# A change to a kernel

A Trainium2 kernel in Tile. Each change is traced through the code before it is run; then its result is given, and at the end why.

## The inputs

From the reference program:

~~~python
kernel_name = 'mk_sandwich_d1_jaxref_r8_e9f66d'
~~~

The reference program's inputs, by name, type and shape:

~~~text
L0_attn_x: float32 [1, 2048, 256]
L0_attn_wq_codes: float32 [256, 2048]
L0_attn_wq_scales: float32 [8, 2048]
L0_attn_bq: float32 [2048]
L0_attn_wk_codes: float32 [256, 2048]
L0_attn_wk_scales: float32 [8, 2048]
L0_attn_bk: float32 [2048]
L0_attn_wv_codes: float32 [256, 2048]
L0_attn_wv_scales: float32 [8, 2048]
L0_attn_bv: float32 [2048]
L0_attn_wo_codes: float32 [2048, 256]
L0_attn_wo_scales: float32 [64, 256]
L0_attn_bo: float32 [256]
L0_ffn_Wr: float32 [256, 8]
L0_ffn_Wg: float32 [8, 256, 176]
L0_ffn_Wu: float32 [8, 256, 176]
L0_ffn_Wd: float32 [8, 176, 256]
~~~

## The kernel

This version passes the check below. Parts that the changes do not touch are left out, as marked.

~~~python
from contextlib import ExitStack
import concourse.bass as bass
import concourse.tile as tile
from concourse import bass_isa, mybir
from concourse.masks import make_identity
from concourse._compat import with_exitstack
F32 = mybir.dt.float32
F32R = mybir.dt.float32r
BF = mybir.dt.bfloat16
HP = mybir.dt.float16
I32 = mybir.dt.int32
U32 = mybir.dt.uint32
AF = mybir.ActivationFunctionType
ALU = mybir.AluOpType
AX = mybir.AxisListType
PSUM = bass.MemoryType.PSUM
DRAM = bass.MemoryType.DRAM
S = 2048
D = 256
NH = 16
F = NH * 128
NT = S // 128
E = 8
I = 176
EI = E * I
NCH = EI // 128
EPS = 1e-5
ISQ = 1.0 / 128.0 ** 0.5
XS = 1024.0
PS = 16384.0
NX = 21
@with_exitstack
def sandwich(
    ctx: ExitStack,
# ... lines 35 to 49 left out
    wg: bass.AP,
    wu: bass.AP,
    wd: bass.AP,
    sel8: bass.AP,
    out: bass.AP,
):
    nc = tc.nc
    const = ctx.enter_context(tc.tile_pool(name="const", bufs=1))
    dram = ctx.enter_context(tc.tile_pool(name="dram", bufs=1, space=DRAM))
    ot_d = [dram.tile([128, 2, NH, 2, 256], HP, name=f"ot_d{b}") for b in range(4)]
    nhalf = const.tile([128, 4], F32)
    nc.gpsimd.memset(nhalf, -0.5)
    bT = const.tile([128, 3, NH], F32)
    bqs = const.tile([128, 2, NH], F32)
    sig = const.tile([128, 4, 3], F32)
    ssc = const.tile([128, 2], F32)
    sgv = const.tile([128, 1], F32)
    def rstd_of(mv, n, pool):
        v = pool.tile([128, n], F32, name="ln_v")
        nc.vector.tensor_scalar(v, mv[:, :, 1], EPS, None, ALU.add)
        r = pool.tile([128, n], F32, name="ln_r")
        nc.gpsimd.tensor_tensor(r, v, nhalf[:, :n], ALU.pow)
        return r
    manual = ctx.enter_context(tc.manual_schedule())
    ident = const.tile([128, 128], F32)
    iota8 = const.tile([128, 8], F32)
    one3 = const.tile([3, 128], F32)
    bvT = bT[:, 2]
    bv3 = const.tile([128, NH, 3], BF)
    rst = const.tile([128, 2, E], F32)
    rw = const.tile([128, 2, 2, E], F32R)
    res = const.tile([128, 2, NH], F32)
    def tail_consts(i):
        if i == 0:
            nc.sync.dma_start(out=rst, in_=wr.rearrange("(kc p) e -> p kc e", p=128))
            nc.gpsimd.iota(iota8, [[1, 8]], base=0, channel_multiplier=0,
                           allow_small_or_imprecise_dtypes=True)
        else:
            nc.gpsimd.tensor_copy(bv3[:, :, 0], bvT)
            nc.gpsimd.tensor_tensor(res[:, 0], bvT, bv3[:, :, 0], ALU.subtract)
            nc.gpsimd.tensor_copy(bv3[:, :, 1], res[:, 0])
            nc.gpsimd.tensor_tensor(res[:, 1], res[:, 0], bv3[:, :, 1], ALU.subtract)
            nc.gpsimd.tensor_copy(bv3[:, :, 2], res[:, 1])
            nc.gpsimd.tensor_copy(rw[:, 0], rst)
            nc.gpsimd.tensor_tensor(rw[:, 1], rst, rw[:, 0].bitcast(F32), ALU.subtract)
    small = ctx.enter_context(tc.tile_pool(name="small", bufs=4))
    proj_ctx = ExitStack()
    xpool = proj_ctx.enter_context(tc.tile_pool(name="xT", bufs=1, side="right"))
    xnT = xpool.tile([128, NT, 4, 128], HP)
    wpool = proj_ctx.enter_context(tc.tile_pool(name="w", bufs=2, side="right"))
    stage = proj_ctx.enter_context(tc.tile_pool(name="stage", bufs=1, side="right"))
    W = {}
    raw = {}
    def load_w(p, which, piece):
# ... lines 104 to 107 left out
        }[which]
        cols = bass.ts(p, 256)
        if piece == 0:
            raw[(p, which)] = (
                stage.tile([128, 2, 256], F32, name="st_s"),
                stage.tile([128, 2, 256], F32, name="st_c"),
            )
        sc, cd = raw[(p, which)]
        if piece < 4:
            sv = scales.rearrange("(kc b) n -> b kc n", b=4)
            nc.gpsimd.dma_start(
                out=sc[32 * piece : 32 * piece + 32],
                in_=sv[piece : piece + 1, :, cols].to_broadcast([32, 2, 256]),
            )
        else:
            kc = piece - 4
            nc.gpsimd.dma_start(out=cd[:, kc], in_=codes[bass.ts(kc, 128), cols])
    def weight_steps(h, t):
        if h % 2 == 1:
            v_at, p = 3, (h + 3) // 2
        else:
            v_at, p = None, h // 2 + 1
        if p >= NH // 2:
            return
        if h == 0:
# ... lines 133 to 137 left out
            done = {5: "v", 13: "k"}
        elif v_at is None:
            plan = {i: ("k", (i,)) for i in range(6)}
            plan.update({8 + i: ("q", (i,)) for i in range(6)})
            done = {7: "k", 15: "q"}
        else:
            plan = {v_at + i: ("v", (i,)) for i in range(6)}
            done = {v_at + 7: "v"}
        if h == 1 and t == 1:
            dequant(1, "q")
        if t in plan:
# ... lines 149 to 153 left out
    IX = {"q": 0, "k": 1, "v": 2}
    def scale_s(which):
        f = sig[:, 2, IX[which] : IX[which] + 1]
        ps, sc, cd = raw[(0, which)]
        nc.scalar.activation(sc, ps, AF.Copy, scale=f)
        raw[(0, which)] = (sc, cd)
    def dequant(p, which):
        sc, cd = raw.pop((p, which))
        f = sig[:, 2, IX[which] : IX[which] + 1]
        if p > 0:
            nc.gpsimd.tensor_scalar(sc, sc, f, 1.0, ALU.mult, ALU.mult)
        w = wpool.tile([128, 2, 256], BF, name="w" + which)
        nc.gpsimd.tensor_tensor(w, cd, sc, ALU.mult)
        W[(p, which)] = w
    psA = ctx.enter_context(tc.tile_pool(name="psA", bufs=1, space=PSUM))
    psS = ctx.enter_context(tc.tile_pool(name="psS", bufs=3, space=PSUM))
    def s_pair():
        return psS.tile([128, 2, 512], F32, name="s", tag="s", bufs=3)
    kqv = ctx.enter_context(tc.tile_pool(name="kqv", bufs=2))
    soft_ctx, pt_ctx = ExitStack(), ExitStack()
    K = {}
    Q = {}
    V = {}
    pending = []
    def flush():
        while pending:
            pending.pop(0)()
    def proj_psum(tag):
        if tag == "s":
            return s_pair()[:, 0]
        return psA.tile([128, 512], F32, name="pj", tag=tag)
    KP = {}
    def kq_tile(which, h, b):
        if which == "q":
            return kqv.tile([128, 2, 512], HP, name="qT", bufs=3)
        if b % 2 == 0:
            KP[h] = kqv.tile([128, 2, 2, 512], HP, name="kT", tag="x", bufs=NX)
        return KP[h][:, b % 2]
    def proj_qk(which, h, b, tag="pj", wide=None):
        w = W[(h // 2, which)]
        bias = bqs[:, IX[which], h : h + 1]
        ps = proj_psum(tag)
        col = bass.ts(h % 2, 128)
        n = 0
        for kc in range(2):
            for hl in range(2):
                nc.tensor.matmul(
                    ps, w[:, kc, col], xnT[:, 4 * b : 4 * b + 4, hl * 2 + kc, :],
                    start=(n == 0), stop=(n == 3),
                )
                n += 1
        t = kq_tile(which, h, b)
        if wide is None:
            nc.scalar.activation(t[:, 0, :], ps, AF.Identity, bias=bias)
            pending.append(lambda: nc.vector.scalar_tensor_tensor(
                t[:, 1, :], ps, bias, t[:, 0, :], ALU.add, ALU.subtract
            ))
        else:
            t32 = wide.tile([128, 512], F32, name="t32")
            nc.scalar.activation(t32, ps, AF.Identity, bias=bias)
            nc.gpsimd.tensor_copy(t[:, 0, :], t32)
            nc.gpsimd.tensor_tensor(t[:, 1, :], t32, t[:, 0, :], ALU.subtract)
        (Q if which == "q" else K)[(h, b)] = t
    def proj_v(p, t0, n, tag="pj", wide=None):
        w = W[(p, "v")]
        ps = proj_psum(tag)
        for j in range(n):
            i = 0
            for kc in range(2):
                for hl in range(2):
                    nc.tensor.matmul(
                        ps[:, bass.ts(j, 256)], xnT[:, t0 + j, hl * 2 + kc, :],
                        w[:, kc, :], start=(i == 0), stop=(i == 3),
                    )
                    i += 1
        if t0 % 4 == 0:
            V[(p, t0 // 4)] = kqv.tile([128, 2, 4, 256], HP, name="v", tag="x", bufs=NX)
        v = V[(p, t0 // 4)]
        sl = slice(t0 % 4, t0 % 4 + n)
        psv = ps[:, : n * 256].rearrange("p (t d) -> p t d", d=256)
        if wide is None:
            nc.scalar.copy(v[:, 0, sl, :], psv)
            pending.append(lambda: nc.vector.tensor_tensor(
                v[:, 1, sl, :], psv, v[:, 0, sl, :], ALU.subtract
            ))
        else:
            t32 = wide.tile([128, 512], F32, name="t32")[:, : n * 256].rearrange(
                "p (t d) -> p t d", d=256
            )
            nc.scalar.copy(t32, psv)
            nc.gpsimd.tensor_copy(v[:, 0, sl, :], t32)
            nc.gpsimd.tensor_tensor(v[:, 1, sl, :], t32, v[:, 0, sl, :], ALU.subtract)
# ... lines 246 to 249 left out
    with tc.tile_pool(name="start", bufs=4) as st:
        xv = x.rearrange("b (c p t) d -> p (b c) t d", p=128, t=4)
        xts = [st.tile([128, 4, D], F32, name="xt") for c in range(4)]
        s8 = st.tile([8, 2, 128], F32, bufs=1)
        smax = st.tile([128, 3, 128], F32, bufs=1)
        b48 = st.tile([48, 128], F32, bufs=1)
        sc8 = st.tile([8, 3, 256], F32, bufs=1)
# ... lines 257 to 270 left out
        ):
            nc.gpsimd.dma_start(out=sc8[:, i], in_=scales[:, 0:256])
            cd = st.tile([128, 2, 256], F32, name="cd0", bufs=3)
# ... lines 274 to 277 left out
        for q in range(4):
            hs = slice(4 * q, 4 * q + 4)
            wc = kqv.tile([128, 4, D], F32, name="woc", tag="x", bufs=NX)
            nc.sync.dma_start(out=wc, in_=co[:, hs])
            ws = kqv.tile([128, 4, D], F32, name="wos", tag="x", bufs=NX)
# ... lines 283 to 290 left out
        def scale_bcast(which, ps):
            i, cd = cds[which]
            for kc in range(2):
                nc.tensor.matmul(
                    ps[:, bass.ts(kc, 256)], s8[:, kc], sc8[:, i], start=True, stop=True
                )
            sc = st.tile([128, 2, 256], F32, name="sc0", bufs=3)
            raw[(0, which)] = (ps.rearrange("p (k n) -> p k n", k=2), sc, cd)
        sm = st.tile([128, 8], F32, bufs=1)
        t3 = st.tile([3, 6], F32, bufs=1)
        sgp = {}
        def sig_bias():
            ps = psA.tile([128, 512], F32, name="bps", tag="pj")
            nc.tensor.transpose(ps[:, :48], b48, ident[:48, :48])
            sgp["b"] = ps
        def sig_local():
            ps = sgp["b"][:, :48].rearrange("p (i h) -> p i h", i=3)
            nc.vector.tensor_reduce(
                sm[:, 3:5], ps[:, 0:2], AX.X, ALU.max, apply_absolute_value=True
            )
            nc.vector.scalar_tensor_tensor(
                sm[:, 0:2], sm[:, 3:5], 1.0 / XS, sm[:, 0:2], ALU.mult, ALU.max
            )
            nc.vector.tensor_copy(bT, ps)
        def sig_rows():
            ps = psA.tile([128, 512], F32, name="smt", tag="pj")
            nc.tensor.transpose(ps[:3, :128], sm[:, 0:3], ident)
            sgp["t"] = ps
        def sig_pow():
            nc.vector.tensor_reduce(t3[:, 0:1], sgp["t"][:3, :128], AX.X, ALU.max)
            nc.vector.tensor_scalar(t3[:, 1:2], t3[:, 0:1], 1e-30, None, ALU.max)
            nc.vector.tensor_scalar(
                t3.bitcast(I32)[:, 2:3], t3.bitcast(I32)[:, 1:2], 0x7F800000, None,
                ALU.bitwise_and,
            )
            nc.vector.tensor_scalar(t3[:, 3:6], ident[:3, :3], t3[:, 2:3], None, ALU.mult)
            ps = psA.tile([128, 512], F32, name="sgb", tag="pj")
            nc.tensor.matmul(ps[:, :3], one3, t3[:, 3:6], start=True, stop=True)
            sgp["s"] = ps
        def sig_all():
            nc.vector.tensor_scalar(sig[:, 0], sgp["s"][:, :3], 0.125, None, ALU.mult)
            nc.vector.reciprocal(sig[:, 1], sig[:, 0])
            nc.vector.tensor_scalar(sig[:, 2], sig[:, 1], 1.0 / XS, None, ALU.mult)
        def sig_rest():
            for i in range(2):
                nc.vector.tensor_scalar(
                    bqs[:, i], bT[:, i], sig[:, 1, i : i + 1], None, ALU.mult
                )
            nc.vector.scalar_tensor_tensor(
                ssc[:, 0:1], sig[:, 0, 0:1], ISQ, sig[:, 0, 1:2], ALU.mult, ALU.mult
            )
            nc.vector.tensor_scalar(ssc[:, 1:2], ssc[:, 0:1], -1.0, None, ALU.mult)
        mvs, rs, nbs, xns, xps = {}, {}, {}, {}, {}
        def ln0_stats(c, between=None):
            mvs[c] = st.tile([128, 4, 2], F32, name="mv")
            bs = st.tile([128, 4, 6], F32, name="bs")
# ... lines 347 to 352 left out
            v = st.tile([128, 4], F32, name="v0")
# ... lines 354 to 356 left out
            rs[c] = st.tile([128, 4], F32, name="r0")
            nc.gpsimd.tensor_tensor(rs[c], v, nhalf, ALU.pow)
        def ln0_nb(c):
            nbs[c] = st.tile([128, 4], F32, name="nb0")
            nc.vector.scalar_tensor_tensor(
                nbs[c], mvs[c][:, :, 0], -1.0, rs[c], ALU.mult, ALU.mult
            )
        def ln0_norm(c, eng):
            xns[c] = st.tile([128, 4, D], F32, name="xn", bufs=4)
            for t in range(4):
                r = rs[c][:, t : t + 1]
                if eng is nc.scalar:
# ... lines 369 to 371 left out
                    )
                else:
                    eng.tensor_scalar(
                        xns[c][:, t, :], xts[c][:, t, :], mvs[c][:, t, 0:1], r,
                        ALU.subtract, ALU.mult,
                    )
        def ln0_tr(c):
            xps[c] = s_pair()
            for t in range(4):
                for kc in range(2):
                    nc.tensor.transpose(
                        xps[c][:, kc, bass.ts(t, 128)], xns[c][:, t, bass.ts(kc, 128)], ident
                    )
        def xn_part(c, hl):
            return xnT[:, 4 * c : 4 * c + 4, 2 * hl : 2 * hl + 2, :].rearrange(
                "p t k q -> p k t q"
            )
        def ln0_high(c):
            nc.scalar.copy(
                xn_part(c, 0), xps[c].rearrange("p k (t q) -> p k t q", q=128)
            )
        def ln0_low(c):
            nc.vector.tensor_tensor(
                xn_part(c, 1), xps[c].rearrange("p k (t q) -> p k t q", q=128),
                xn_part(c, 0), ALU.subtract,
            )
# ... lines 398 to 412 left out
        scale_bcast("v", psA.tile([128, 512], F32, name="scv", tag="pv"))
# ... lines 414 to 435 left out
        dequant(0, "v")
        proj_qk("q", 0, 0, "pv")
        flush()
        ln0_low(3)
        proj_qk("k", 0, 1, "s")
        flush()
        proj_qk("k", 0, 2)
        proj_qk("k", 0, 3, "pv")
        flush()
    pt = pt_ctx.enter_context(tc.tile_pool(name="pt", bufs=2, reuse_waits="tile"))
    soft = soft_ctx.enter_context(tc.tile_pool(name="soft", bufs=2, reuse_waits="tile"))
    PT, PTL = {}, {}
    def scores_half(h, t, half, m):
        q = Q[(h, t // 4)]
        qc = bass.ts(t % 4, 128)
        s = s_pair()
        for j in range(2):
            k = K[(h, 2 * half + j)]
            nc.tensor.matmul(s[:, j, :], q[:, 0, qc], k[:, 0, :], start=True, stop=False)
            nc.tensor.matmul(s[:, j, :], q[:, 0, qc], k[:, 1, :], start=False, stop=False)
        for j in range(2):
            k = K[(h, 2 * half + j)]
            nc.tensor.matmul(s[:, j, :], q[:, 1, qc], k[:, 0, :], start=False, stop=True)
        nc.vector.tensor_reduce(m[:, half : half + 1], s, AX.XY, ALU.max)
        return s
    def negmax(m):
        nc.vector.tensor_scalar(
            m[:, 2:3], m[:, 0:1], m[:, 1:2], ssc[:, 1:2], ALU.max, ALU.mult
        )
    def softmax(pair, m):
        p = soft.tile([128, S], F32, name="p")
        for i, s in enumerate(pair):
            nc.scalar.activation(
                p[:, bass.ts(i, 1024)], s,
                AF.Exp, bias=m[:, 2:3], scale=ssc[:, 0:1], accum_out=m[:, 3 + i : 4 + i],
            )
        return p
    def recip(m):
        nc.vector.tensor_scalar(
            m[:, 5:6], m[:, 3:4], m[:, 4:5], 1.0 / PS, ALU.add, ALU.mult
        )
        nc.vector.reciprocal(m[:, 6:7], m[:, 5:6])
    def high_part(h, t, m, p):
        ph = kqv.tile([128, S], HP, name="ph", tag="x", bufs=NX)
        nc.scalar.activation(ph, p, AF.Copy, scale=m[:, 6:7])
        if t % 4 == 0:
            PT[(h, t // 4)] = pt.tile([128, 4, 16, 128], HP, name="pth")
        nc.sync.dma_start_transpose(
            out=PT[(h, t // 4)][:, t % 4], in_=ph
        )
        return ph
    LOW = {}
    def low_half(half, h, t, m, p, ph):
        if half == 0:
            LOW[(h, t)] = kqv.tile([128, S], HP, name="pl", tag="x", bufs=NX)
        pl = LOW[(h, t)]
        cs = bass.ts(half, 1024)
        nc.vector.scalar_tensor_tensor(
            pl[:, cs], p[:, cs], m[:, 6:7], ph[:, cs], ALU.mult, ALU.subtract
        )
        if half == 1:
            if t % 4 == 0:
                PTL[(h, t // 4)] = pt.tile([128, 4, 16, 128], HP, name="ptl")
            nc.sync.dma_start_transpose(
                out=PTL[(h, t // 4)][:, t % 4], in_=LOW.pop((h, t))
            )
    pvps = {}
    def halves(t):
        return t.rearrange("p (f q) -> p f q", f=2)
    PV_ORDER = [(c, i) for c in range(16) for i in (0, 1)]
    PV_ORDER += [(c, 2) for c in range(16)]
    def pv_part(h, b, e):
        if e == 0:
            pvps[(h, b)] = psA.tile([128, 512], F32, name="pv")
        ps = pvps[(h, b)]
        dc = bass.ts(h % 2, 128)
        for n in range(6 * e, 6 * e + 6):
            c, i = PV_ORDER[n]
            d = (PTL if i == 2 else PT)[(h, b)]
            nc.tensor.matmul(
                ps, V[(h // 2, c // 4)][:, i % 2, c % 4, dc], d[:, :, c, :],
                start=(n == 0), stop=(n == 47),
            )
        if e == 7:
            if (h, b) == (NH - 1, 3):
                o = kqv.tile([128, 2, 2, 256], HP, name="o_last", tag="x", bufs=NX)
                ps2 = halves(ps)
                nc.scalar.activation(o[:, :, 0, :], ps2, AF.Copy, scale=1.0 / PS)
                nc.vector.scalar_tensor_tensor(
                    o[:, :, 1, :], ps2, 1.0 / PS, o[:, :, 0, :], ALU.mult, ALU.subtract
                )
            else:
                o = soft.tile([128, 2, 2, 256], HP, name="o", bufs=1)
                t32 = soft.tile([128, 512], F32, name="t32")
                nc.scalar.activation(t32, ps, AF.Copy, scale=1.0 / PS)
                nc.gpsimd.tensor_copy(o[:, :, 0, :], halves(t32))
                nc.gpsimd.tensor_tensor(
                    o[:, :, 1, :], halves(t32), o[:, :, 0, :], ALU.subtract
                )
            nc.gpsimd.dma_start(
                out=ot_d[b][:, :, h].rearrange("p f l q -> p f (l q)"),
                in_=o.rearrange("p f l q -> p f (l q)"),
            )
    QK = {0: ("q", 0, 1), 2: ("k", 1, 0), 4: ("q", 0, 2), 6: ("k", 1, 1),
          8: ("q", 0, 3), 10: ("k", 1, 2), 12: ("q", 1, 0), 14: ("k", 1, 3)}
    LASTQ = {0: 1, 1: 2, 4: 3}
    def fill(h, t):
        p = h // 2
        if h == 0 and t < 6:
            proj_v(0, 4 + 2 * t, 2, "pv")
        if h == NH - 1:
            if t in LASTQ:
                proj_qk("q", h, LASTQ[t], wide=soft)
        elif t in QK:
            kind, dh, b = QK[t]
            if h + dh < NH:
                proj_qk(kind, h + dh, b, wide=soft)
        elif h % 2 == 0:
            if t in (3, 5) and h > 0:
                proj_v(p, 12 + (t - 3) // 2, 1, wide=soft)
            elif t == 7 and h > 0:
                proj_v(p, 14, 2, wide=soft)
            elif t >= 9 and p + 1 < NH // 2:
                proj_v(p + 1, (t - 9) // 2, 1, wide=soft)
        elif p + 1 < NH // 2:
            proj_v(p + 1, 4 + t // 2, 1, wide=soft)
    def pv_unit(u):
        n, e = divmod(u - PVLAG, 8)
        if 0 <= n < 4 * NH:
            pv_part(n // 4, n % 4, e)
    def dequant_wo(j):
        sc, cd = wo_raw[j // 2]
        if j % 4 == 0:
            wo.append(kqv.tile([128, 8, D], BF, name="wo", tag="x", bufs=NX))
        hs = slice(2 * (j % 4), 2 * (j % 4) + 2)
        rs = slice(2 * (j % 2), 2 * (j % 2) + 2)
        nc.gpsimd.tensor_tensor(wo[j // 4][:, hs], cd[:, rs], sc[:, rs], ALU.mult)
    def bias_row():
        pb = psA.tile([128, 512], F32, name="pb", tag="pj")
        for h in range(NH):
            nc.tensor.matmul(
                pb[:3, :D], bv3[:, h, :], wo[h // 8][:, h % 8, :],
                start=(h == 0), stop=(h == NH - 1),
            )
        b3 = small.tile([3, D], F32, name="b3", bufs=1)
        nc.scalar.copy(b3, pb[:3, :D])
        return b3
    def bias_row2(b3):
        pb2 = psA.tile([128, 512], F32, name="pb2", tag="pj")
        nc.tensor.matmul(pb2[:, :D], one3, b3, start=True, stop=True)
        nc.vector.tensor_copy(crow, pb2[:, :D])
    def split_piece(dst, stg, on_pool):
        nc.scalar.copy(dst[0], stg)
        eng = nc.gpsimd if on_pool else nc.vector
        eng.tensor_tensor(dst[1], stg, dst[0].bitcast(F32), ALU.subtract)
    gu_raw = {}
    def load_gu(src, i, pool, tag, bufs, eng=None):
        kc, eh = divmod(i, 2)
        stg = pool.tile([128, 4, I], F32, name="gu_raw", tag=tag, bufs=bufs)
        (eng or nc.sync).dma_start(
            out=stg,
            in_=src.rearrange("e (kc p) i -> kc p e i", p=128)[kc][:, 4 * eh : 4 * eh + 4],
        )
        return stg
    def split_gu(dst, i, stg, on_pool):
        kc, eh = divmod(i, 2)
        cs = slice(64 * eh, 64 * eh + 64)
        split_piece(
            (dst[:, 0, kc, :, cs], dst[:, 1, kc, :, cs]),
            stg.rearrange("p e i -> p (e i)").rearrange("p (r c) -> p c r", c=NCH), on_pool,
        )
    OIN = {}
    def load_oi(b, half, j, tag="x", eng=None):
        oi = kqv.tile(
            [128, 4, 2, 256], HP, name="oi", tag=tag, bufs=NX
        )
        (eng or nc.sync).dma_start(
            out=oi.rearrange("p h l q -> p (h l q)"),
            in_=ot_d[b][:, half, 4 * j : 4 * j + 4].rearrange("p h l q -> p (h l q)"),
        )
        OIN[(b, half, j)] = oi
    PVLAG = 13
    NS = NH * NT
    prev = None
    gw, crow, brow = None, None, None
    gst = {}
    AT, MV, XT, CT = {}, {}, {}, {}
    OPS = {}
    def aux_psum(shape, dtype, name, tag):
        if tag == "s":
            return psS.tile(shape, dtype, name=name + "_s", tag="s", bufs=3)
        return psA.tile(shape, dtype, name=name, tag=tag)
    def op_mm(b, half, js, tag="pj", part=3):
        if js[0] == 0:
            if half == 0:
                AT[b] = kqv.tile([128, 4, D], F32, name="at", tag="x", bufs=NX)
                MV[b] = small.tile([128, 4, 2], F32, name="mv")
        first = (0, 3) if part == 2 else (0,)
        last = (part, 3)
        if js[0] in first:
            OPS[(b, half)] = aux_psum([128, 2, D], F32, "op", tag)
        ps = OPS[(b, half)]
        for j in js:
            oi = OIN.pop((b, half, j))
            for t in range(2):
                for hh in range(4):
                    for hl in range(2):
                        nc.tensor.matmul(
                            ps[:, t], oi[:, hh, hl, bass.ts(t, 128)],
                            wo[j // 2][:, 4 * (j % 2) + hh, :],
                            start=(j in first and t == 0 and hh == 0 and hl == 0),
                            stop=(j in last and t == 1 and hh == 3 and hl == 1),
                        )
        at = AT[b]
        tt = slice(2 * half, 2 * half + 2)
        cb = crow.unsqueeze(1).to_broadcast([128, 2, D])
        if js[-1] == 3:
            add = at[:, tt] if part == 2 else cb
            nc.vector.scalar_tensor_tensor(
                at[:, tt], ps, sig[:, 0, 2:3], add, ALU.mult, ALU.add,
            )
            stats(at, MV[b], 2 * half, 2 * half + 2)
        elif js[-1] == part:
            nc.scalar.activation(at[:, tt], ps, AF.Copy, scale=sig[:, 0, 2:3])
            nc.gpsimd.tensor_tensor(at[:, tt], at[:, tt], cb, ALU.add)
    def op_pass(b, half, tag="pj"):
        op_mm(b, half, (0, 1, 2, 3), tag)
    def stats(src, mv, t0, t1):
        bs = small.tile([128, 4, 6], F32, name="bs")
        for t in range(t0, t1):
            nc.vector.bn_stats(bs[:, t], src[:, t, :])
        for t in range(t0, t1):
            nc.vector.bn_aggr(mv[:, t, :], bs[:, t])
    def norm(dst, src, mv, r):
        for t in range(4):
            nc.vector.tensor_scalar(
                dst[:, t, :], src[:, t, :], mv[:, t, 0:1], r[:, t : t + 1],
                ALU.subtract, ALU.mult,
            )
    R1, R2, MV2 = {}, {}, {}
    def ln_a(b):
        R1[b] = rstd_of(MV[b], 4, small)
    def ln_b1(b):
        norm(AT[b], AT[b], MV[b], R1[b])
        nc.vector.tensor_tensor(X1[b], AT[b], X1[b], ALU.add)
    def ln_b2(b):
        MV2[b] = small.tile([128, 4, 2], F32, name="mv2")
        stats(X1[b], MV2[b], 0, 4)
        R2[b] = rstd_of(MV2[b], 4, small)
    def ln_c(b):
        norm(AT[b], X1[b], MV2[b], R2[b])
    X1 = {}
    XV = x.rearrange("b (c p t) d -> p (b c) t d", p=128, t=4)
    GW_LOAD = {2: 0, 4: 1, 6: 2, 8: 3}
    GW_SPLIT = {5: 0, 7: 1, 9: 2, 11: 3}
    OI_LOAD = {
        3: (0, 1, 0), 5: (0, 1, 1), 7: (0, 1, 2), 9: (1, 0, 0), 10: (1, 0, 1),
        12: (0, 0, 3), 13: (0, 1, 3), 14: (1, 0, 2),
    }
    OI_USE = {
        5: (0, (0,)), 6: (0, (1,)), 7: (0, (2,)), 8: (1, (0,)), 9: (1, (1,)), 10: (1, (2,)),
        14: (0, (3,)), 15: (1, (3,)),
    }
    def early(t):
        nonlocal crow, brow
        if t == 7:
            crow = small.tile([128, D], F32, name="crow", bufs=1)
            brow = kqv.tile([128, D], F32, name="brow", tag="x", bufs=NX)
            nc.sync.dma_start(out=brow, in_=bo.partition_broadcast(128))
        if t == 9:
            gst["b3"] = bias_row()
        if t == 11:
            bias_row2(gst.pop("b3"))
        if t == 13:
            nc.gpsimd.tensor_tensor(crow, crow, brow, ALU.add)
        if t in (8, 10, 12):
            load_oi(0, 0, t // 2 - 4, eng=nc.scalar)
    def late(t):
        nonlocal gw
        if t == 5:
            proj_ctx.close()
            rp = ctx.enter_context(tc.tile_pool(name="gw", bufs=1, side="right"))
            gw = rp.tile([128, 2, 2, NCH, 128], F32R)
        if t in OI_USE:
            op_mm(0, *OI_USE[t], "pj", 2)
        if t in GW_SPLIT:
            split_gu(gw, GW_SPLIT[t], gst.pop(GW_SPLIT[t]), True)
        if t in GW_LOAD:
            i = GW_LOAD[t]
            gst[i] = load_gu(wg, i, kqv, "x", NX, nc.scalar)
        if t in OI_LOAD:
            load_oi(*OI_LOAD[t], eng=nc.scalar)
        if t == 11:
            X1[0] = kqv.tile([128, 4, D], F32, name="x1_0", tag="x", bufs=NX)
            nc.scalar.dma_start(out=X1[0], in_=XV[:, 0])
    defer = False
    prev2 = None
    for g in range(NS + 2):
        h, t = divmod(g, NT)
        live = g < NS
        if live:
            m = small.tile([128, 8], F32, name="m", bufs=6)
            s0 = scores_half(h, t, 0, m)
            if g == 0:
                proj_v(0, 0, 2)
                proj_v(0, 2, 2, "pv")
        if prev is not None:
            recip(prev[2])
        if prev2 is not None:
            low_half(1, *prev2)
        flush()
        if defer:
            pv_unit(2 * g - 1)
            defer = False
        pv_unit(2 * g)
        if prev is not None:
            prev = (*prev, high_part(*prev))
# ... lines 753 to 758 left out
        prev2 = prev
        first = live and (2 * g + 1 - PVLAG) % 8 == 0
        if not first:
            pv_unit(2 * g + 1)
        if live:
            fill(h, t)
        if first and h == NH - 1:
            defer = True
        elif first:
            pv_unit(2 * g + 1)
        if live:
            prev = (h, t, m, p)
        else:
            prev = None
        if live:
            weight_steps(h, t)
        if h == 0 and t in (8, 9):
            tail_consts(t - 8)
        if 7 <= g < 15:
            dequant_wo(g - 7)
        if h == NH - 2:
            early(t)
        if h == NH - 1:
            late(t)
        if g == NS:
            ln_a(0)
        if g == NS + 1:
            load_oi(1, 0, 3)
            ust = [load_gu(wu, 0, kqv, "x", NX)]
            ust += [load_gu(wu, i, kqv, "x", NX) for i in range(1, 4)]
            ln_b1(0)
    UEND = 2 * (NS + 2)
    def tr(b, kc, tag="pj"):
        xn = AT[b]
        if kc == 0 and b == 0:
            XT[b] = [
                kqv.tile([128, 2, 512], F32R, name="xT0", tag="x", bufs=NX)
                for _ in range(2)
            ]
        elif kc == 0:
            xt = tl.tile([128, 2, 2, 512], F32R, name="xT", bufs=2)
            XT[b] = [xt[:, 0], xt[:, 1]]
        xh, xl = XT[b]
        ps = aux_psum([128, 512], F32, "trp", tag)
        for t in range(4):
            nc.tensor.transpose(ps[:, bass.ts(t, 128)], xn[:, t, bass.ts(kc, 128)], ident)
        nc.scalar.copy(xh[:, kc], ps)
        nc.vector.tensor_tensor(xl[:, kc], ps, xh[:, kc].bitcast(F32), ALU.subtract)
    LGT, LG, CW = {}, {}, {}
    def router_a(b, tag="pj"):
        xT = XT[b]
        ps = aux_psum([8, 512], F32, "rp", tag)
        n = 0
        for kc in range(2):
            for a, w in ((0, 0), (1, 0), (0, 1)):
                nc.tensor.matmul(
                    ps, rw[:, w, kc, :], xT[a][:, kc, :], start=(n == 0), stop=(n == 5)
                )
                n += 1
        if b == 0:
            LGT[b] = kqv.tile([8, 512], F32, name="lgT0", tag="x", bufs=NX)
        else:
            LGT[b] = tl.tile([8, 512], F32, name="lgT", tag="sg", bufs=3)
        nc.scalar.copy(LGT[b], ps)
    def router_b(b, tag="pj"):
        ps = aux_psum([128, 4, 8], F32, "lgp", tag)
        for t in range(4):
            nc.tensor.transpose(ps[:, t], LGT[b][:, bass.ts(t, 128)], ident[:8, :8])
        lg = small.tile([128, 4, 8], F32, name="lg", bufs=1)
        nc.vector.tensor_copy(lg, ps)
        mx = small.tile([128, 4, 8], F32, name="mx", bufs=1)
        ix = small.tile([128, 4, 8], U32, name="ix", bufs=1)
        for t in range(4):
            nc.vector.max(mx[:, t, :], lg[:, t, :])
        for t in range(4):
            nc.vector.max_index(ix[:, t, :], mx[:, t, :], lg[:, t, :])
        d12 = small.tile([128, 4, 2], F32, name="d12", bufs=1)
        nc.vector.tensor_tensor(d12[:, :, 0], mx[:, :, 0], mx[:, :, 1], ALU.subtract)
        nc.vector.tensor_tensor(d12[:, :, 1], mx[:, :, 1], mx[:, :, 0], ALU.subtract)
        w12 = small.tile([128, 4, 2], F32, name="w12", bufs=1)
        nc.scalar.activation(w12, d12, AF.Sigmoid)
        ixf = small.tile([128, 4, 2], F32, name="ixf", bufs=1)
        nc.vector.tensor_copy(ixf, ix[:, :, 0:2])
        LG[b] = (ixf, w12)
    def router_c(b):
        ixf, w12 = LG.pop(b)
        cw = small.tile([128, 2, 4, 8], F32, name="cw", bufs=1)
        sh = [128, 2, 4, 8]
        io = iota8.unsqueeze(1).unsqueeze(1).to_broadcast(sh)
        nc.vector.tensor_tensor(
            cw, io, ixf.rearrange("p t j -> p j t").unsqueeze(3).to_broadcast(sh),
            ALU.is_equal,
        )
        nc.vector.tensor_tensor(
            cw, cw, w12.rearrange("p t j -> p j t").unsqueeze(3).to_broadcast(sh), ALU.mult
        )
        cx = tl.tile([128, 4, 8, 16], F32, name="cx", tag="sg", bufs=3)
        sx = [128, 4, 8, 16]
        nc.vector.tensor_tensor(
            cx, cw[:, 0].unsqueeze(3).to_broadcast(sx), cw[:, 1].unsqueeze(3).to_broadcast(sx),
            ALU.add,
        )
        CW[b] = cx
    CU = {}
    def router_d(b, tag="pj"):
        cx = CW.pop(b)
        pc = aux_psum([128, 512], F32, "pct", tag)
        for t in range(4):
            nc.tensor.transpose(
                pc[:, bass.ts(t, 128)], cx[:, t].rearrange("p e r -> p (e r)"), ident
            )
        CU[b] = tl.tile([128, 512], F32, name="cu", bufs=2)
        nc.scalar.copy(CU[b], pc)
    HS, DPS = {}, {}
    def gate_up(b, c):
        xT = XT[b]
        ps = psS.tile([128, 2, 512], F32, name="gup", tag="s", bufs=3)
        for i, w in enumerate((gw, uw)):
            n = 0
            for kc in range(2):
# ... lines 879 to 884 left out
        sg = tl.tile([128, 512], F32, name="sg", bufs=3)
        cu = CU[b]
        cg = tl.tile([128, 512], F32, name="cg", bufs=2)
        hh = tl.tile([128, 2, 512], F32R, name="hh", bufs=3)
        ends = b == 3 and c >= NCH - 2
        parts = 2 if b == 3 and c == NCH - 1 else 1
        def low(f):
            fs = bass.ts(f, 512 // parts)
            nc.scalar.copy(hh[:, 0, fs], sg[:, fs])
            (nc.vector if ends else nc.gpsimd).tensor_tensor(
                hh[:, 1, fs], sg[:, fs], hh[:, 0, fs].bitcast(F32), ALU.subtract
            )
        for f in range(parts):
            fs = bass.ts(f, 512 // parts)
            nc.scalar.activation(sg[:, fs], ps[:, 0, fs], AF.Sigmoid)
            nc.vector.tensor_tensor(sg[:, fs], sg[:, fs], ps[:, 0, fs], ALU.mult)
# ... lines 901 to 904 left out
        low(parts - 1)
        HS[(b, c)] = hh
    def down(b, c):
        hh = HS.pop((b, c))
        if c == 0:
            two = psS.tile([128, 4, D], F32, name="dps", tag="s", bufs=3)
            one = psA.tile([128, 2, D], F32, name="dpa", tag="pj") if b == 3 else two
            DPS[b] = (one, two)
        for t in range(4):
            dps = DPS[b][t // 2]
            tc_ = bass.ts(t, 128)
            for i, (a, w) in enumerate(((0, 0), (0, 1), (1, 0))):
                nc.tensor.matmul(
                    dps[:, t, :], hh[:, a, tc_], dw[:, w, c],
                    start=(c == 0 and t % 2 == 0 and i == 0),
                    stop=(c == NCH - 1 and t % 2 == 1 and i == 2),
                )
    YT = {}
    def fin0(b):
        y = kqv.tile([128, 4, D], F32, name="y", tag="x", bufs=NX)
        nc.scalar.copy(y, DPS.pop(b)[1])
        YT[b] = y
    MV3, R3 = {}, {}
    def fin1(b):
        MV3[b] = small.tile([128, 4, 2], F32, name="mv3")
        stats(YT[b], MV3[b], 0, 4)
        R3[b] = rstd_of(MV3[b], 4, small)
    def fin2(b):
        y = YT[b]
        norm(y, y, MV3[b], R3[b])
        nc.vector.tensor_tensor(y, y, X1[b], ALU.add)
        nc.sync.dma_start(
            out=OV[:, b], in_=y
        )
    def loads(b, n=8):
        for i in range(n):
            load_oi(b, i // 4, i % 4)
    def fin_last(b):
        y = kqv.tile([128, 4, D], F32, name="y", tag="x", bufs=NX)
        mv = small.tile([128, 4, 2], F32, name="mv3")
        r = []
        for half, dps in enumerate(DPS[b]):
            t0 = 2 * half
            stats(dps, mv, t0, t0 + 2)
            r.append(rstd_of(mv[:, t0 : t0 + 2], 2, small))
        nb = small.tile([128, 2], F32, name="nb", bufs=1)
        for t in range(2):
# ... lines 952 to 958 left out
        for t in range(2):
# ... lines 960 to 962 left out
            )
        for half in range(2):
            ts_ = slice(2 * half, 2 * half + 2)
            nc.vector.tensor_tensor(y[:, ts_], y[:, ts_], X1[b][:, ts_], ALU.add)
            nc.sync.dma_start(out=OV[:, b, ts_], in_=y[:, ts_])
    OV = out.rearrange("b (c p t) d -> p (b c) t d", p=128, t=4)
    dsrc = wd.rearrange("e i d -> (e i) d").rearrange("(p c) d -> p c d", c=NCH)
    def load_d(c0):
        stg = kqv.tile([128, 4, D], F32, name="draw", tag="x", bufs=NX)
        c1 = min(c0 + 4, NCH)
        nc.sync.dma_start(out=stg[:, : c1 - c0], in_=dsrc[:, c0:c1])
        return stg, c0, c1
    def split_d(stg, c0, c1):
        split_piece((dw[:, 0, c0:c1], dw[:, 1, c0:c1]), stg[:, : c1 - c0], True)
    def load_x1(b):
        if b == 1:
            X1[b] = kqv.tile([128, 4, D], F32, name="x1_1", tag="x", bufs=NX)
        else:
            X1[b] = kqv.tile([128, 4, D], F32, name=f"x1_{b}", tag="x", bufs=NX)
        nc.sync.dma_start(out=X1[b], in_=XV[:, b])
    pv_unit(UEND)
    soft_ctx.close()
    nc.scalar.activation(sgv, ssc[:, 0:1], AF.Sigmoid)
    uwp = ctx.enter_context(tc.tile_pool(name="uw", bufs=1, side="right", reuse_waits="tile"))
    uw = uwp.tile([128, 2, 2, NCH, 128], F32R)
    d0 = load_d(0)
    d1 = load_d(4)
    op_mm(1, 0, (0, 1, 2), "s")
    ln_b2(0)
    split_gu(uw, 0, ust[0], True)
    ln_c(0)
    for e in range(1, 5):
        pv_unit(UEND + e)
    tr(0, 0, "s")
    tr(0, 1, "s")
    split_gu(uw, 1, ust[1], False)
    op_mm(1, 0, (3,), "s")
    for j in range(4):
        load_oi(1, 1, j)
    router_a(0, "s")
    for e in range(5, 7):
        pv_unit(UEND + e)
    split_gu(uw, 2, ust[2], True)
    router_b(0, "s")
    split_gu(uw, 3, ust[3], False)
    for e in range(7, 9):
        pv_unit(UEND + e)
    pt_ctx.close()
    tl = ctx.enter_context(tc.tile_pool(name="tl", bufs=1, reuse_waits="tile"))
    dw = tl.tile([128, 2, NCH, D], F32R)
    router_c(0)
    split_d(*d0)
    load_x1(1)
    op_mm(1, 1, (0, 1), "s")
    router_d(0, "s")
    split_d(*d1)
    op_mm(1, 1, (2, 3), "s")
    ln_a(1)
    d2 = load_d(8)
    PREP = {
        0: [ln_c],
        1: [lambda b: tr(b, 0)],
        2: [lambda b: tr(b, 1)],
# ... lines 1026 to 1030 left out
    PREP2 = {
        5: [lambda b: op_pass(b, 0)],
        7: [lambda b: op_pass(b, 1)],
        8: [ln_a],
        9: [ln_b1],
        10: [ln_b2],
    }
    FIRST = {
        0: [lambda: ln_b1(1)],
        1: [lambda: ln_b2(1)],
        2: [lambda: ln_c(1), lambda: split_d(*d2), lambda: load_x1(2)],
        3: [lambda: op_pass(2, 0, "pv")],
        5: [lambda: tr(1, 0), lambda: op_pass(2, 1, "pv"), lambda: loads(3, 7)],
        6: [lambda: tr(1, 1)],
        7: [lambda: router_a(1)],
        8: [lambda: router_b(1), lambda: router_c(1), lambda: ln_a(2)],
        9: [lambda: router_d(1), lambda: ln_b1(2)],
        10: [lambda: ln_b2(2)],
    }
    FIN = {2: fin1, 3: fin2}
    loads(2)
    for q in range(4 * NCH + 2):
        b, c = divmod(q, NCH)
        if b < 4:
            gate_up(b, c)
        if q >= 2:
            pb, pc_ = divmod(q - 2, NCH)
            down(pb, pc_)
            if pc_ == NCH - 1 and pb < 3:
                fin0(pb)
        if b == 0:
            for f in FIRST.get(c, []):
                f()
        elif b < 3:
            for f in PREP.get(c, []):
                f(b + 1)
        if b == 1:
            for f in PREP2.get(c, []):
                f(b + 2)
        if 0 < b < 4 and c in FIN:
            FIN[c](b - 1)
        if (b, c) == (1, 3):
            load_oi(3, 1, 3)
            load_x1(3)
    fin_last(3)
_INS = [
# ... lines 1077 to 1082 left out
def kernel(**inputs):
    import numpy as np
    import concourse.bacc as bacc
    from concourse.bass_utils import run_bass_kernel_spmd
    nc = bacc.Bacc("TRN2", target_bir_lowering=False, num_devices=1)
    arrays, args = {}, []
    def add(name, a):
        a = np.ascontiguousarray(a)
        arrays[name] = a
        args.append(
            nc.dram_tensor(name, a.shape, mybir.dt.from_np(a.dtype), kind="ExternalInput").ap()
        )
# ... lines 1095 to 1101 left out
    args.append(nc.dram_tensor("out_0", (1, S, D), F32, kind="ExternalOutput").ap())
# ... lines 1103 to 1107 left out
~~~

## The check

Each version is built for the chip and then run in the instruction-level simulator with its race detector on. The run must end, and the outputs must be finite and agree with the reference within bounds. A version can fail by a data race, a semaphore race, a deadlock, NaN or inf, wrong values, a read of memory that it has not written, or a refusal by the build. The simulator fills memory that was never written with NaN and refuses most reads of bytes that still belong to an earlier tile. Tile gives a tile its slot at its first write; tiles of one tag take their slots in the order in which the code first writes them, while other ready work may be reordered; a deadlock over slots is found when the kernel is built.

## Change 1, to the kernel above

~~~diff
--- before.py
+++ after.py
@@ -28,7 +28,7 @@
 ISQ = 1.0 / 128.0 ** 0.5
 XS = 1024.0
 PS = 16384.0
-NX = 21
+NX = 22
 @with_exitstack
 def sandwich(
     ctx: ExitStack,
@@ -56,7 +56,7 @@
     nc = tc.nc
     const = ctx.enter_context(tc.tile_pool(name="const", bufs=1))
     dram = ctx.enter_context(tc.tile_pool(name="dram", bufs=1, space=DRAM))
-    ot_d = [dram.tile([128, 2, NH, 2, 256], HP, name=f"ot_d{b}") for b in range(4)]
+    ot_d = [dram.tile([128, 2, NH - 1, 2, 256], HP, name=f"ot_d{b}") for b in range(4)]
     nhalf = const.tile([128, 4], F32)
     nc.gpsimd.memset(nhalf, -0.5)
     bT = const.tile([128, 3, NH], F32)
@@ -442,7 +442,7 @@
         proj_qk("k", 0, 2)
         proj_qk("k", 0, 3, "pv")
         flush()
-    pt = pt_ctx.enter_context(tc.tile_pool(name="pt", bufs=2, reuse_waits="tile"))
+    pt = pt_ctx.enter_context(tc.tile_pool(name="pt", bufs=3, reuse_waits="tile"))
     soft = soft_ctx.enter_context(tc.tile_pool(name="soft", bufs=2, reuse_waits="tile"))
     PT, PTL = {}, {}
     def scores_half(h, t, half, m):
@@ -478,10 +478,10 @@
     def high_part(h, t, m, p):
         ph = kqv.tile([128, S], HP, name="ph", tag="x", bufs=NX)
         nc.scalar.activation(ph, p, AF.Copy, scale=m[:, 6:7])
-        if t % 4 == 0:
-            PT[(h, t // 4)] = pt.tile([128, 4, 16, 128], HP, name="pth")
+        if t % 2 == 0:
+            PT[(h, t // 2)] = pt.tile([128, 2, 16, 128], HP, name="pth")
         nc.sync.dma_start_transpose(
-            out=PT[(h, t // 4)][:, t % 4], in_=ph
+            out=PT[(h, t // 2)][:, t % 2], in_=ph
         )
         return ph
     LOW = {}
@@ -494,12 +494,13 @@
             pl[:, cs], p[:, cs], m[:, 6:7], ph[:, cs], ALU.mult, ALU.subtract
         )
         if half == 1:
-            if t % 4 == 0:
-                PTL[(h, t // 4)] = pt.tile([128, 4, 16, 128], HP, name="ptl")
+            if t % 2 == 0:
+                PTL[(h, t // 2)] = pt.tile([128, 2, 16, 128], HP, name="ptl")
             nc.sync.dma_start_transpose(
-                out=PTL[(h, t // 4)][:, t % 4], in_=LOW.pop((h, t))
+                out=PTL[(h, t // 2)][:, t % 2], in_=LOW.pop((h, t))
             )
     pvps = {}
+    O15 = {}
     def halves(t):
         return t.rearrange("p (f q) -> p f q", f=2)
     PV_ORDER = [(c, i) for c in range(16) for i in (0, 1)]
@@ -509,40 +510,45 @@
             pvps[(h, b)] = psA.tile([128, 512], F32, name="pv")
         ps = pvps[(h, b)]
         dc = bass.ts(h % 2, 128)
-        for n in range(6 * e, 6 * e + 6):
+        f = e // 4
+        for n in range(12 * (e % 4), 12 * (e % 4) + 12):
             c, i = PV_ORDER[n]
-            d = (PTL if i == 2 else PT)[(h, b)]
+            d = (PTL if i == 2 else PT)[(h, 2 * b + f)]
             nc.tensor.matmul(
-                ps, V[(h // 2, c // 4)][:, i % 2, c % 4, dc], d[:, :, c, :],
-                start=(n == 0), stop=(n == 47),
+                ps[:, bass.ts(f, 256)], V[(h // 2, c // 4)][:, i % 2, c % 4, dc],
+                d[:, :, c, :], start=(n == 0), stop=(n == 47),
             )
         if e == 7:
+            if h == NH - 1:
+                o = kqv.tile([128, 2, 2, 256], HP, name="o_last", tag="x", bufs=NX)
+                O15[b] = o
+            else:
+                o = soft.tile([128, 2, 2, 256], HP, name="o", bufs=1)
             if (h, b) == (NH - 1, 3):
-                o = kqv.tile([128, 2, 2, 256], HP, name="o_last", tag="x", bufs=NX)
                 ps2 = halves(ps)
                 nc.scalar.activation(o[:, :, 0, :], ps2, AF.Copy, scale=1.0 / PS)
                 nc.vector.scalar_tensor_tensor(
                     o[:, :, 1, :], ps2, 1.0 / PS, o[:, :, 0, :], ALU.mult, ALU.subtract
                 )
             else:
-                o = soft.tile([128, 2, 2, 256], HP, name="o", bufs=1)
                 t32 = soft.tile([128, 512], F32, name="t32")
                 nc.scalar.activation(t32, ps, AF.Copy, scale=1.0 / PS)
                 nc.gpsimd.tensor_copy(o[:, :, 0, :], halves(t32))
                 nc.gpsimd.tensor_tensor(
                     o[:, :, 1, :], halves(t32), o[:, :, 0, :], ALU.subtract
                 )
-            nc.gpsimd.dma_start(
-                out=ot_d[b][:, :, h].rearrange("p f l q -> p f (l q)"),
-                in_=o.rearrange("p f l q -> p f (l q)"),
-            )
+            if h < NH - 1:
+                nc.gpsimd.dma_start(
+                    out=ot_d[b][:, :, h].rearrange("p f l q -> p f (l q)"),
+                    in_=o.rearrange("p f l q -> p f (l q)"),
+                )
     QK = {0: ("q", 0, 1), 2: ("k", 1, 0), 4: ("q", 0, 2), 6: ("k", 1, 1),
           8: ("q", 0, 3), 10: ("k", 1, 2), 12: ("q", 1, 0), 14: ("k", 1, 3)}
     LASTQ = {0: 1, 1: 2, 4: 3}
     def fill(h, t):
         p = h // 2
-        if h == 0 and t < 6:
-            proj_v(0, 4 + 2 * t, 2, "pv")
+        if h == 0 and t < 5:
+            proj_v(0, 6 + 2 * t, 2, "pv", wide=soft)
         if h == NH - 1:
             if t in LASTQ:
                 proj_qk("q", h, LASTQ[t], wide=soft)
@@ -551,14 +557,17 @@
             if h + dh < NH:
                 proj_qk(kind, h + dh, b, wide=soft)
         elif h % 2 == 0:
-            if t in (3, 5) and h > 0:
-                proj_v(p, 12 + (t - 3) // 2, 1, wide=soft)
-            elif t == 7 and h > 0:
-                proj_v(p, 14, 2, wide=soft)
-            elif t >= 9 and p + 1 < NH // 2:
-                proj_v(p + 1, (t - 9) // 2, 1, wide=soft)
+            if t == 1 and h > 0:
+                proj_v(p, 14, 1, wide=soft)
+            elif t == 3 and h > 0:
+                proj_v(p, 15, 1, wide=soft)
+            elif t >= 5 and p + 1 < NH // 2:
+                if h > 0 or t > 7:
+                    proj_v(p + 1, (t - 5) // 2, 1, wide=soft)
+                elif t == 7:
+                    proj_v(p + 1, 0, 2, wide=soft)
         elif p + 1 < NH // 2:
-            proj_v(p + 1, 4 + t // 2, 1, wide=soft)
+            proj_v(p + 1, 6 + t // 2, 1, wide=soft)
     def pv_unit(u):
         n, e = divmod(u - PVLAG, 8)
         if 0 <= n < 4 * NH:
@@ -606,15 +615,14 @@
         )
     OIN = {}
     def load_oi(b, half, j, tag="x", eng=None):
-        oi = kqv.tile(
-            [128, 4, 2, 256], HP, name="oi", tag=tag, bufs=NX
-        )
+        n = 4 if j < 3 else 3
+        oi = kqv.tile([128, n, 2, 256], HP, name="oi", tag=tag, bufs=NX)
         (eng or nc.sync).dma_start(
             out=oi.rearrange("p h l q -> p (h l q)"),
-            in_=ot_d[b][:, half, 4 * j : 4 * j + 4].rearrange("p h l q -> p (h l q)"),
-        )
-        OIN[(b, half, j)] = oi
-    PVLAG = 13
+            in_=ot_d[b][:, half, 4 * j : 4 * j + n].rearrange("p h l q -> p (h l q)"),
+        )
+        OIN[(b, half, j)] = [oi[:, hh] for hh in range(n)]
+    PVLAG = 9
     NS = NH * NT
     prev = None
     gw, crow, brow = None, None, None
@@ -637,11 +645,13 @@
         ps = OPS[(b, half)]
         for j in js:
             oi = OIN.pop((b, half, j))
+            if j == 3:
+                oi.append(O15[b][:, half])
             for t in range(2):
                 for hh in range(4):
                     for hl in range(2):
                         nc.tensor.matmul(
-                            ps[:, t], oi[:, hh, hl, bass.ts(t, 128)],
+                            ps[:, t], oi[hh][:, hl, bass.ts(t, 128)],
                             wo[j // 2][:, 4 * (j % 2) + hh, :],
                             start=(j in first and t == 0 and hh == 0 and hl == 0),
                             stop=(j in last and t == 1 and hh == 3 and hl == 1),
@@ -686,15 +696,16 @@
         norm(AT[b], X1[b], MV2[b], R2[b])
     X1 = {}
     XV = x.rearrange("b (c p t) d -> p (b c) t d", p=128, t=4)
-    GW_LOAD = {2: 0, 4: 1, 6: 2, 8: 3}
+    GW_LOAD = {1: 0, 3: 1, 5: 2, 7: 3}
     GW_SPLIT = {5: 0, 7: 1, 9: 2, 11: 3}
     OI_LOAD = {
-        3: (0, 1, 0), 5: (0, 1, 1), 7: (0, 1, 2), 9: (1, 0, 0), 10: (1, 0, 1),
-        12: (0, 0, 3), 13: (0, 1, 3), 14: (1, 0, 2),
+        2: (0, 1, 0), 4: (0, 1, 1), 6: (0, 1, 2), 8: (0, 0, 3), 9: (0, 1, 3),
+        10: (1, 0, 0), 11: (1, 0, 1), 12: (1, 0, 2), 13: (1, 0, 3),
     }
     OI_USE = {
-        5: (0, (0,)), 6: (0, (1,)), 7: (0, (2,)), 8: (1, (0,)), 9: (1, (1,)), 10: (1, (2,)),
-        14: (0, (3,)), 15: (1, (3,)),
+        5: (0, 0, (0,)), 6: (0, 0, (1,)), 7: (0, 0, (2,)), 8: (0, 1, (0,)), 9: (0, 1, (1,)),
+        10: (0, 1, (2,)), 11: (0, 0, (3,)),
+        12: (1, 0, (0,)), 13: (1, 0, (1,)), 14: (1, 0, (2,)), 15: (1, 0, (3,)),
     }
     def early(t):
         nonlocal crow, brow
@@ -717,7 +728,10 @@
             rp = ctx.enter_context(tc.tile_pool(name="gw", bufs=1, side="right"))
             gw = rp.tile([128, 2, 2, NCH, 128], F32R)
         if t in OI_USE:
-            op_mm(0, *OI_USE[t], "pj", 2)
+            b = OI_USE[t][0]
+            op_mm(*OI_USE[t], "pj", 2 if b == 0 else 3)
+            if t == 11:
+                op_mm(0, 1, (3,), "pj", 2)
         if t in GW_SPLIT:
             split_gu(gw, GW_SPLIT[t], gst.pop(GW_SPLIT[t]), True)
         if t in GW_LOAD:
@@ -725,9 +739,12 @@
             gst[i] = load_gu(wg, i, kqv, "x", NX, nc.scalar)
         if t in OI_LOAD:
             load_oi(*OI_LOAD[t], eng=nc.scalar)
-        if t == 11:
+        if t == 0:
             X1[0] = kqv.tile([128, 4, D], F32, name="x1_0", tag="x", bufs=NX)
             nc.scalar.dma_start(out=X1[0], in_=XV[:, 0])
+        LN0 = {12: ln_a, 13: ln_b1, 14: ln_b2, 15: ln_c}
+        if t in LN0:
+            LN0[t](0)
     defer = False
     prev2 = None
     for g in range(NS + 2):
@@ -739,6 +756,7 @@
             if g == 0:
                 proj_v(0, 0, 2)
                 proj_v(0, 2, 2, "pv")
+                proj_v(0, 4, 2, "s", wide=soft)
         if prev is not None:
             recip(prev[2])
         if prev2 is not None:
@@ -781,12 +799,9 @@
         if h == NH - 1:
             late(t)
         if g == NS:
-            ln_a(0)
-        if g == NS + 1:
-            load_oi(1, 0, 3)
-            ust = [load_gu(wu, 0, kqv, "x", NX)]
-            ust += [load_gu(wu, i, kqv, "x", NX) for i in range(1, 4)]
-            ln_b1(0)
+            ust = [load_gu(wu, i, kqv, "x", NX) for i in range(4)]
+            for j in range(4):
+                load_oi(1, 1, j)
     UEND = 2 * (NS + 2)
     def tr(b, kc, tag="pj"):
         xn = AT[b]
@@ -987,26 +1002,19 @@
     uw = uwp.tile([128, 2, 2, NCH, 128], F32R)
     d0 = load_d(0)
     d1 = load_d(4)
-    op_mm(1, 0, (0, 1, 2), "s")
-    ln_b2(0)
+    loads(2)
     split_gu(uw, 0, ust[0], True)
-    ln_c(0)
-    for e in range(1, 5):
-        pv_unit(UEND + e)
     tr(0, 0, "s")
+    pv_unit(UEND + 1)
+    split_gu(uw, 1, ust[1], False)
     tr(0, 1, "s")
-    split_gu(uw, 1, ust[1], False)
-    op_mm(1, 0, (3,), "s")
-    for j in range(4):
-        load_oi(1, 1, j)
+    pv_unit(UEND + 2)
+    split_gu(uw, 2, ust[2], True)
     router_a(0, "s")
-    for e in range(5, 7):
-        pv_unit(UEND + e)
-    split_gu(uw, 2, ust[2], True)
+    pv_unit(UEND + 3)
+    split_gu(uw, 3, ust[3], False)
     router_b(0, "s")
-    split_gu(uw, 3, ust[3], False)
-    for e in range(7, 9):
-        pv_unit(UEND + e)
+    pv_unit(UEND + 4)
     pt_ctx.close()
     tl = ctx.enter_context(tc.tile_pool(name="tl", bufs=1, reuse_waits="tile"))
     dw = tl.tile([128, 2, NCH, D], F32R)
@@ -1048,7 +1056,6 @@
         10: [lambda: ln_b2(2)],
     }
     FIN = {2: fin1, 3: fin2}
-    loads(2)
     for q in range(4 * NCH + 2):
         b, c = divmod(q, NCH)
         if b < 4:
~~~

### Trace

1. The diff, hunk by hunk.
 - `NX` 21 to 22: one more slot for tag "x" of `kqv`.
 - `ot_d`: 15 heads instead of 16.
 - `pt`: bufs 3, and `pth`/`ptl` become [128,2,16,128], keyed by `t // 2`.
 - `O15` is added. `pv_part` runs two column halves of 12 matmuls per unit. `o_last` is used for every block of head 15, and head 15 has no DRAM store.
 - `fill`: V projections move, with `wide=soft`.
 - `load_oi`: 3 heads for j = 3, and a list goes into `OIN`.
 - `PVLAG` 13 to 9.
 - `op_mm`: appends `O15[b][:, half]`.
 - `GW_LOAD`, `OI_LOAD`, `OI_USE`, `late`: new times, `X1[0]` at t = 0, LN of block 0 at t = 12..15.
 - g = 0: one more `proj_v`, tag "s".
 - g = NS: four `load_gu` and four `load_oi(1, 1, j)`.
 - After the loop: `loads(2)` moves up to just after `d1`; pv units, splits, `tr` and routers are interleaved anew.

2. PSUM groups in `pv_part`. Units e = 0..3 write columns 0..255 with n = 0..47; e = 4..7 write columns 256..511. Does the second `start` spoil the first half? The Trainium skill's PSUM page says a first matmul clears has_written bits over the whole 2 KiB bank, not data. The first half is complete at e = 3, so its sums stay. The operand `d[:, :, c, :]` is [128,2,128], 256 columns. Sound.

3. Timing of P tiles. Unit u = 9 + 8n + e. First trip: u = 9 at g = 4, where high parts t = 0..3 and low parts t = 0..2 exist. e = 4 (u = 13) comes at g = 6 and needs t = 2, 3: written. For half-block k the last unit is u = 12 + 4k, at g = 2k + 6; half-block k + 3 first writes `pth` at g = 2k + 7 and `ptl` at g = 2k + 8. Three slots suffice. Last: n = 63, e = 7 gives u = 520. `UEND` is 516, and units 516..520 are all called. The deferred unit of g = 252 runs at g = 253.

4. V coverage. Pair 0: t0 = 0, 2, 4 at g = 0, then 6, 8, 10, 12, 14 at t = 0..4; at g = 4 `fill` precedes unit 9. Pair 1: 0–1 at h = 0 t = 7, then 2..5 at t = 9..15, 6..13 in h = 1, and 14, 15 at h = 2 t = 1, 3; its first PV unit is u = 73, g = 36 (t = 4), and `fill` comes first. Tiles are made at t0 = 0, 4, 8, 12 before the other pieces. Pair 0's last unit is u = 72, g = 36, before V(2,0) at t = 5. `done = {5: "v"...` precedes t = 7; the body of that step is partly left out.

5. Head 15 and DRAM. Are heads 12..14 stored before `12:15` is loaded? Head 14 ends at u = 488, g = 244; for b = 0 it ends at u = 464, g = 232, before the load at g = 248. `O15[0]` is written at g = 248 and read at t = 11; `O15[1]` at g = 252 and read at t = 15. Slice `[:, half]` is [128,2,256], matching `oi[hh][:, hl, ...]`. Bank "pj" is held by `OPS[(1, 0)]` from t = 12 to 15, and no `fill` of h = 15 takes it then (`LASTQ` ends at 4). The list and shapes agree.

6. LN of block 0. `MV[0]` is complete at t = 11 after both halves, and `ln_a` follows at t = 12. `X1[0]` is loaded at t = 0. These reads have writers.

7. Space. Each "x" slot is 4096 B, so +4 KiB. `pt` goes from 2·2·16 KiB = 64 KiB to 2·3·8 KiB = 48 KiB. While `pt` is open the total shrinks.

8. Slots of tag "x" in the loop. At g = 7: raw `wo` 8, K 3, V 5, `ph`/`pl` 2, `wo` 1, total 19. Head 15: t = 0 gives K 2, V 4, `wo` 2, `ph`/`pl` 2, oi 3, `X1[0]` 1 = 14; adding loads and subtracting uses, the count peaks near 19 at t = 5, when `AT[0]` is added before its oi is released. Under 22.

9. At g = 256: V 4, `wo` 2, `ph`/`pl` 2, `X1[0]`, `AT[0]`, `AT[1]`, `O15[1]`, `O15[2]` = 13, then `ust` 4 and oi(1,1) 4 = 21. At g = 257 `low_half(1, ...)` releases `ph` and `pl`: 19. `d0`, `d1`: 21.

10. Now `loads(2)` asks for 8 more. Is anything of the 21 dead by then? V of pair 7 is read by units 517..520; `wo` by later `op_mm`; `X1[0]` by `fin2`; `AT[0]` by `tr(0, ...)`; `AT[1]` by `op_mm(1, 1, ...)`; `O15[1]` and `O15[2]` by j = 3 of blocks 1 and 2; `ust` by the four splits; oi(1,1) by `op_mm(1, 1, ...)`; `d0`, `d1` by `split_d` after `dw`. None is dead. One slot is free, so the first oi gets it and seven wait.

11. Which releases can come without a later "x" tile? `split_gu(uw, 0, ust[0], True)` releases one, for the second oi. Next is `tr(0, 0, "s")`, whose `nc.scalar.copy(xh[:, kc], ps)` first writes `xT0`, an "x" tile that must come after all eight oi tiles. Six of those still wait. The copy stands on ScalarE in front of the copies of `split_gu` 1, 2 and 3 in code order, which `tc.manual_schedule()` keeps, so those `ust` tiles stay.

12. Can PE release V first? PE order: unit 517, transposes of kc 1, unit 518, `router_a` matmuls, unit 519, unit 520. V(7,0) is last read at n = 32..38 of the second half, units 519 and after. `router_a` needs `xT0`, so those wait too. `AT[0]` can be released after the kc 1 transposes: one more oi, five still waiting. oi(1,1) is released only by `op_mm(1, 1, ...)`, later on PE.

13. Correction to step 12: V(7,0) has c = 0..3 with i = 2 at n = 32..35, inside unit 519; the conclusion is unchanged. The cycle: oi of block 2 waits for slots of `ust` 1..3 and V; these wait behind `tr` and `router_a`; those wait for `xT0`; `xT0` waits behind the oi tiles in tag order.

14. Could reordering break it? Freely moving splits and units 519–520 ahead would release enough, but the code is under `tc.manual_schedule()`, which points to code order on each engine. In the earlier placement `loads(2)` stood after units and splits had released their tiles. This leaves some doubt only.

15. Forecast: data flow, PSUM groups and DRAM indices hold. The fault met first is the slot shortage at the moved `loads(2)`, 29 live tiles against 22 slots, which the build should report as a deadlock.

Verdict before the run: it deadlocks (chance of passing: 10 in 100).

### Result

The version deadlocked.

~~~text
DeadlockException: Deadlock detected!
Tile oi_17791 (needed by I-17792, InstDMACopy from kernel.py::620) is waiting for a slot of tag 'x' of pool 'kqv' (bufs=22); all of that tag's slots are held by at_17399, draw_17781, draw_17783, gu_raw_17723, gu_raw_17725, gu_raw_17727, o_last_17377, o_last_17698, oi_17729, oi_17731, oi_17733, oi_17735, oi_17785, oi_17787, oi_17789, v_13678, v_14219, v_14753, v_15283, wo_1154, wo_871, x1_0_16511.
If the tiles on a line above must be live at the same time, raise bufs= for their tag or give some of them another tag.
  line 1110, in kernel: with tile.TileContext(nc) as tc:
~~~

## Trying a fix

Steps 10 to 13 found it: the moved `loads(2)` fills tag 'x' (bufs=22). oi_17785, oi_17787 and oi_17789 got slots; oi_17791, the fourth of eight, waits while gu_raw_17723, 17725, 17727 and the four v tiles stay held. The call must follow their releases.

~~~diff
--- before.py
+++ after.py
@@ -1003,5 +1003,4 @@
     d0 = load_d(0)
     d1 = load_d(4)
-    loads(2)
     split_gu(uw, 0, ust[0], True)
     tr(0, 0, "s")
@@ -1025,4 +1024,5 @@
     router_d(0, "s")
     split_d(*d1)
+    loads(2)
     op_mm(1, 1, (2, 3), "s")
     ln_a(1)
~~~

Without the eight tiles, `ust[0]` and the free slot serve both `xT0` tiles, reaching 22. Splits, `tr`, the router and unit 520 then release theirs. After `split_d(*d1)` 12 tiles are live, so the loads make 20, and `d2` follows three releases. The exact fit at `xT0` is the slot risk. The tail's SBUF total and the new numeric paths look sound by count. Chance of passing: 88 in 100.

The patched version passed the check.

The pass confirms that removing the eight early tiles breaks the slot cycle and that the exact fit at `xT0` holds; the patched version was not run on a chip. It cures the fault by moving one call. The try's sentence "The call must follow their releases" is stricter than the rule: the call may stand before some of these releases, as long as none that it needs stands behind a later tile of the tag. It gives up issuing these loads ahead of the last PV units and the `uw` splits. The earlier place, just before the `q` loop, would also serve by count.

## Why change 1 failed

By the check's rule on slots, tiles of one tag get theirs in the order of their first writes in the code. A batch of loads may therefore wait only for releases that do not themselves need a later tile of that tag. Before the change `loads(2)` stood after `d2 = load_d(8)`, behind the first writes of `xT0` and `lgT0` and behind the last reads of V and `ust`.

On a chip. The build stops while the instructions are being ordered, so no program exists and nothing reaches a chip.

The trace in hindsight. The forecast was right, by the real cause. Steps 9 to 13 decided it. Three slips. Step 12's PE order leaves out the transposes of `router_b(0, "s")`, which stand between units 519 and 520 and also wait behind `xT0`, so the conclusion stands. Step 12's "n = 32..38" is false; V(7,0) is last read at n = 32..35, as step 13 corrects. Step 8 adds `AT[0]` at t = 5, where only its `kqv.tile` call stands; its first write, and so its slot, comes at t = 7, with `nc.scalar.activation(at[:, tt], ps, ...)` for `js[-1] == part`. The count at t = 5 is therefore one too high, which leaves its conclusion, under 22, standing. Step 14's doubt, whether reordering frees enough slots, is settled: it does not. Step 4 touched the left-out body of `weight_steps`, and the verdict did not rest on it.

To carry over. When a batch of loads into a shared tag moves earlier, count the tiles live at the new place, then check that each needed release comes from an instruction that does not itself stand behind a later tile of that tag.
